# A change to a kernel

A Trainium2 kernel in raw Bass. Each change is traced through the code before it is run; then its result is given, and at the end why.

## The inputs

The reference program's inputs, by name, type and shape:

~~~text
L0_attn_x: float32 [4, 512, 128]
L0_attn_W_dq: float32 [64, 128]
L0_attn_W_uq: float32 [128, 64]
L0_attn_W_dkv: float32 [64, 128]
L0_attn_W_uk: float32 [128, 64]
L0_attn_W_uv: float32 [128, 64]
L0_attn_W_o: float32 [128, 128]
L0_ffn_router_w: float32 [128, 8]
L0_ffn_w0_kernel: float32 [8, 128, 688]
L0_ffn_w1_kernel: float32 [8, 128, 688]
L0_ffn_wo_kernel: float32 [8, 688, 128]
L1_attn_Wq: float32 [128, 128]
L1_attn_Wk: float32 [128, 128]
L1_attn_Wv: float32 [128, 128]
L1_attn_Wo: float32 [128, 128]
L1_attn_bo: float32 [128]
L1_ffn_Wr1: float32 [128, 32]
L1_ffn_br1: float32 [32]
L1_ffn_Wr2: float32 [32, 8]
L1_ffn_br2: float32 [8]
L1_ffn_Ws1: float32 [128, 512]
L1_ffn_bs1: float32 [512]
L1_ffn_Ws2: float32 [512, 128]
L1_ffn_bs2: float32 [128]
L1_ffn_We1: float32 [8, 128, 512]
L1_ffn_be1: float32 [8, 512]
L1_ffn_We2: float32 [8, 512, 128]
L1_ffn_be2: float32 [8, 128]
~~~

## The kernel

This version passes the check below. Parts that the changes do not touch are left out, as marked.

~~~python
from contextlib import ExitStack
import concourse.bass as bass
from concourse import mybir
F32 = mybir.dt.float32
F32R = mybir.dt.float32r
F16 = mybir.dt.float16
U32 = mybir.dt.uint32
I32 = mybir.dt.int32
BF16 = mybir.dt.bfloat16
ALU = mybir.AluOpType
ACT = mybir.ActivationFunctionType
AX = mybir.AxisListType.X
P = 128
BATCH, SEQ, C = 4, 512, 128
TOK = BATCH * SEQ
TILES = TOK // P
QT = SEQ // P
BLOCKS = TOK // 512
EPS = 1e-5
G, E = 8, 8
GTOK = TOK // G
# ... lines 22 to 26 left out
SLOTS = E * CAP
# ... lines 28 to 37 left out
RH = C // 4
# ... lines 39 to 59 left out
HD = C // NH
# ... lines 61 to 74 left out
EARLY = 4 * SLOTS // HID1
SPLIT_ORDER = [("up", e) for e in range(EARLY)] + [("router", 0), ("up", E)] + [("up", e) for e in range(EARLY, E)] + \
# ... lines 77 to 79 left out
CONST_PARTS = [("ident", P), ("upper", P), ("mask_qk", P), ("mask_kq", P), ("rev", E),
               ("q_lo", 1), ("k_lo", 1), ("k_one", 1), ("iota", CAP),
               ("cols", P), ("token", TILES), ("below", E * E), ("e_slots", E), ("spare_slots", E), ("e_id", E),
# ... lines 83 to 88 left out
def constants():
# ... lines 90 to 101 left out
    part("cols")[:] = np.arange(P)
# ... lines 103 to 131 left out
def program(nc, a, const, out):
    ctx = ExitStack()
    with ctx:
# ... lines 135 to 152 left out
        upper_b = sb("upper_b", [P, P], BF16)
        ones_b = sb("ones_b", [P, P], BF16)
# ... lines 155 to 161 left out
        XTH = over("xt_high", "normed", 4 * TOK, [P, TOK], F32R)
# ... lines 163 to 180 left out
        at = [(2 * HID0 + HCH * C) * n for n in range(2)]
# ... lines 182 to 188 left out
        XTL = over("xt_low", "cmb", 0, [P, TOK], F32R)
        wo_h = over("wo_high", "aarena", 4 * EARLY * HID1, [P, 2, HCH, C], F32R)
        w_h = over("w_high", "aarena", 4 * (EARLY * HID1 + 2 * HCH * C), [P, 2, HID0], F32R)
        ei = sb("ei", [P, E, G, CAP])
        eo = sb("eo", [P, G, E, CAP])
        ei_h = over("ei_high", "ei", 0, [P, E, G, CAP], F32R)
# ... lines 195 to 199 left out
        wr1 = sb("wr1", [P, RH])
        wr1_h = sb("wr1_h", [P, RH], F32R)
        wr1_l = sb("wr1_l", [P, RH], F32R)
        br1c = sb("br1c", [RH, 1])
        wr2 = sb("wr2", [RH + 1, E])
# ... lines 205 to 210 left out
        ei_l = over("ei_low", "d1", 0, [P, E, G, CAP], F32R)
# ... lines 212 to 214 left out
        h1 = eo_f[0:RH + 1, 0:TOK]
# ... lines 216 to 236 left out
        m_b = sb("m_b", [P, TILES + 1, E], BF16)
# ... lines 238 to 250 left out
        awk, at = {}, 0
        for n, rows, cols in (("dq", KVL, C), ("uq", C, KVL), ("dkv", KVL, C), ("uk", C, KVL), ("uv", C, KVL),
# ... lines 253 to 255 left out
            awk[n] = eo_f[0:rows, at:at + cols]
            at += cols
# ... lines 258 to 293 left out
        B = [pairs[n // 2][:, n % 2, :] for n in range(8)]
# ... lines 295 to 299 left out
        ranks = experts_of(B[4], TILES * E, TILES + 1)
# ... lines 301 to 311 left out
        ln = sems("ln", "var std xn xt_ps xt xl")
        split_h, split_l, d1_in = sem("split_h"), sem("split_l"), sem("d1_in")
        mx0 = sems("mx0", "xh xlo w_in0 w_in1 wo_in0 wo_in1 wh wl oh ol m1 p1 m1c p2 gates gt cmb ei el hh rest")
        F0 = ("logits shifted ex disp disp_ps up gelu hid down eo eot_ps eot ct_ps ct out x")
        F1 = ("xn_out ones_row h1_ps h1 logits shifted ex m ranked oh table idx spare dlt tanh up silu hi rest_s rest down "
              "sh xg0 xg1 xg2 xt xh xl ys turned taken y_out0 y_out1 sw0 sw1 sw2 yg0 yg1 yg2 yg3 got x")
        AT = ("v_ps v va a_full a_hi a_free mx_ps mx nm_hi nm nm_dma st exp pv os heads")
        MX = "qkv_ps qkv prod made sc_ps sub ex pv_free pv o o_out rows ot_ps ot out_ps x"
        PH = [sems("f0a", F0), sems("at0", AT), sems("f0b", F0),
              sems("f1", F1), sems("at1", MX)]
        PH.append(dict(PH[3]))
        for half, s in enumerate(PH):
            s["half"] = half
            s["split"] = {3: 0, 5: 1}.get(half)
            s["pass"] = {0: 0, 2: 1}.get(half)
            s["pass1"] = {3: 0, 5: 1}.get(half)
        PER1 = dict(xn_out=64, ones_row=1, h1_ps=4, h1=4, logits=1, shifted=1, ex=1, m=1, ranked=1, oh=PAIRS1 // OH_CHUNK, table=1, idx=1,
                    spare=1, dlt=1, tanh=1, up=ICH * UNITS1, silu=ICH * UNITS1, hi=UNITS1 - POOL_UNITS, rest_s=ICH * POOL_UNITS,
                    rest=ICH * (UNITS1 - POOL_UNITS), down=UNITS1, sh=BLOCKS, xg0=320, xg1=320, xg2=320, xt=15, xh=15, xl=15,
                    ys=15, turned=UNITS1, taken=UNITS1, y_out0=128, y_out1=112, sw0=192, sw1=128, sw2=128,
                    yg0=128, yg1=128, yg2=128, yg3=128, got=GROUPS1, x=BLOCKS)
        def n1(s, name, n):
            return n + s["pass1"] * PER1[name]
# ... lines 335 to 337 left out
        def head_products(queries, slot, q0, q1):
            n = q1 - q0
            q4 = queries.rearrange("p (q d) -> p q d", q=n).unsqueeze(3).to_broadcast([P, n, HD, NH])
            k4 = kvT_t[:, slot, 0, :, :].unsqueeze(1).to_broadcast([P, n, HD, NH])
            return prod[:, slot % 2, :].rearrange("p (q d k) -> p q d k", q=NH, d=HD)[:, q0:q1, :, :], q4, k4
        def expert_weights(n):
            which, e = SPLIT_ORDER[n]
            if which == "router":
                return wr1[:, :], wr1_h[:, :], wr1_l[:, :]
# ... lines 347 to 356 left out
        def _(sp):
# ... lines 358 to 375 left out
            sp.dma_start(wr2[0:RH, :], a[f1 + "Wr2"]).then_inc(f1_in, 16)
            sp.dma_start(wr2[RH:RH + 1, :], a[f1 + "br2"].rearrange("(o e) -> o e", o=1)).then_inc(f1_in, 16)
# ... lines 378 to 412 left out
            def mixture1(s):
                for q in range(BLOCKS):
                    sp.wait_ge(ln["xn"], TILES * s["half"] + 4 * q + 4)
# ... lines 416 to 434 left out
                sp.wait_ge(ln["xt_ps"], BLOCKS * (s["half"] + 1))
# ... lines 436 to 465 left out
        def _(pool):
            ch = Chain(pool, pool_self)
            pool.memset(ones_b[:, :], 1.0)
# ... lines 469 to 471 left out
            pool.memset(m_b[:, TILES, :], 0.0).then_inc(zeros_up, 1)
            def token_low(s):
                for q in range(BLOCKS):
                    pool.wait_ge(mx0["xh"], BLOCKS * s["pass"] + q + 1)
                    pool.wait_ge(ln["xt_ps"], BLOCKS * s["half"] + q + 1)
# ... lines 477 to 483 left out
            def low_parts(s):
                def pair(i, last=False):
                    for n in range(2):
# ... lines 487 to 491 left out
                        if n == 0 and s["pass"] == 1:
                            pool.tensor_tensor(u1l[:, bass.ds(i, 1), :], u1[:, bass.ds(i, 1), :],
                                               u1h[:, bass.ds(i, 1), :].bitcast(F32), ALU.subtract).then_inc(split_l, 1)
# ... lines 495 to 499 left out
                                                   ALU.subtract).then_inc(mx0["wl"], 1)
                def gate(t, half):
                    rows = wide_r[:, bass.ds(t, 2), :].bitcast(F32).rearrange("p t (e c) -> p t e c", e=E)
                    dst = cmb[:, 2 * half:2 * half + 2, :].rearrange("p t (e c) -> p t e c", e=E)
                    pool.tensor_tensor(dst, rows, rest[:, bass.ds(t, 2), :].unsqueeze(3).to_broadcast([P, 2, E, CAP]), ALU.mult)\
                        .then_inc(mx0["cmb"], 1)
                pool.wait_ge(mx0["gt"], s["pass"] + 1)
                pool.wait_ge(s["disp_ps"], G)
                if s["pass"] == 1:
                    pool.wait_ge(split_h, EARLY)
                gate(0, 0)
                with pool.Fori(0, E // 2 - 1) as i:
                    pair(i)
                pair(E // 2 - 1, last=True)
            def values(s):
                def fill(b, j):
                    pool.tensor_copy(va[j][:, :, :, 0:HD],
                                     vtok[:, bass.ds(4 * b, 4), 4 * HD * j:4 * HD * (j + 1)]
                                     .rearrange("p t (r d) -> p t r d", r=4)).then_inc(s["va"], 1)
                pool.wait_ge(s["v"], 4)
                for j in range(4):
                    ins = pool.memset(va[j][:, :, :, :], 0.0)
                ch.step(ins)
                for j in range(4):
                    pool.memset(va[j][:, :, :, HD:HD + 1], 1.0)
                for j in range(4):
                    fill(0, j)
                with pool.Fori(0, 3) as i:
                    for j in range(4):
                        pool.wait_ge(s["pv"], 4 * i + j + 1)
                        fill(i + 1, j)
            def mixing(s):
                def products(u, j):
                    pool.wait_ge(s["qkv"], u + 1)
                    if not (isinstance(u, int) and u < 2):
                        pool.wait_ge(s["sc_ps"], u - 1)
                    pool.tensor_tensor(*head_products(q_t[:, j, :], j, NH - POOL_HEADS, NH), ALU.mult).then_inc(s["prod"], 1)
                def weigh(u, j):
                    pool.wait_ge(s["ex"], u + 1)
                    if not (isinstance(u, int) and u < 2):
                        pool.wait_ge(s["pv_free"], u - 1)
                    p4 = pr_t[:, j, :, :].unsqueeze(2).to_broadcast([P, NH, HD, NH])
                    v4 = kvT_t[:, j, 1, :, :].unsqueeze(1).to_broadcast([P, NH, HD, NH])
                    pool.tensor_tensor(pvp[:, j % 2, :].rearrange("p (q d k) -> p q d k", q=NH, d=HD), p4, v4, ALU.mult)\
                        .then_inc(s["pv"], 1)
                def step(u, j, first=False, last=False):
                    if not last:
                        products(u + 1, (j + 1) % 4)
                    if not first:
                        weigh(u - 1, (j + 3) % 4)
                products(0, 0)
                step(0, 0, first=True)
                for u in range(1, 4):
                    step(u, u)
                with pool.Fori(1, BATCH - 1) as i:
                    for n in range(4):
                        step(4 * i + n, n)
                for n in range(4):
# ... lines 558 to 564 stand in the diff
                    full, hi, lo = expert_weights(n)
                    pool.wait_ge(split_h, n + 1)
# ... lines 567 to 576 stand in the diff
                                       hid_h[:, k % RING, :].bitcast(F32), ALU.subtract).then_inc(s["rest_s"], 1)
                pool.wait_ge(s["idx"], n1(s, "idx", 1))
                pool.wait_ge(s["xn_out"], n1(s, "xn_out", 16 * BLOCKS))
                for v in range(STATIC + SPARE):
                    if v >= 3:
                        pool.wait_ge(s["xt"], n1(s, "xt", v - 2))
                    for k in range(4):
                        pool.indirect_dma_start(x_t[:, v % 3, k, :], None, xn_d[:, :],
                                                bass.IndirectOffsetOnAxis(ap=idx_u[:, 4 * TILE_ORDER[v] + k:4 * TILE_ORDER[v] + k + 1],
                                                                          axis=0))\
                            .then_inc(s[f"xg{v % 3}"], 16)
                pool.wait_ge(s["y_out0"], n1(s, "y_out0", 16 * -(-(STATIC + SPARE) // 2)))
                pool.wait_ge(s["y_out1"], n1(s, "y_out1", 16 * ((STATIC + SPARE) // 2)))
                for g in range(GROUPS1):
                    if g >= 4:
                        pool.wait_ge(s["got"], n1(s, "got", g - 3))
                    for n in range(4):
                        col = TILES * (n % 2) + 2 * g + n // 2
                        pool.indirect_dma_start(yk[:, g % 4, n, :], None, y_d[:, :],
                                                bass.IndirectOffsetOnAxis(ap=pos_u[:, col:col + 1], axis=0))\
                            .then_inc(s[f"yg{g % 4}"], 16)
            token_low(PH[0])
            first_low(PH[0])
            low_parts(PH[0])
            values(PH[1])
            token_low(PH[2])
            first_low(PH[2])
            low_parts(PH[2])
            split_weights()
            mixture1(PH[3])
            mixing(PH[4])
            mixture1(PH[5])
        @block.scalar
        def _(act):
            roots = 0
            def norm_std(t0, t1):
                nonlocal roots
                roots += 1
                act.wait_ge(ln["var"], roots)
                act.activation(std[:, t0:t1], std[:, t0:t1], ACT.Sqrt).then_inc(ln["std"], 1)
            def norm(s):
                for q in range(4):
                    act.wait_ge(ln["xt_ps"], BLOCKS * s["half"] + q + 1)
                    dst = XT if s["split"] is None else XTH
                    act.activation(dst[:, 512 * q:512 * q + 512], B[q % 2], ACT.Copy).then_inc(ln["xt"], 1)
            def high_weights(first, last):
                for n in range(first, last):
                    full, hi, _ = expert_weights(n)
                    if n == FIRST_DOWN:
                        act.wait_ge(d1_in, 16 * E1)
                    act.activation(hi, full, ACT.Copy).then_inc(split_h, 1)
            def take(k):
                dst, rows, cols = prepared[k]
                act.wait_ge(prep_ps, k + 1)
                src = B[k % 2][0:rows, 0:cols]
                if k in repeated:
                    src = src.rearrange("p (h d) -> p h d", h=NH).unsqueeze(2).to_broadcast([P, NH, 3, HD])
                act.activation(dst, src, ACT.Copy).then_inc(prep_sb, 1)
            def mixture0(s, first):
                norm(s)
                for q in range(BLOCKS):
                    act.wait_ge(ln["xn"], TILES * s["half"] + 4 * q + 4)
# ... lines 639 to 642 left out
                if not first:
                    act.wait_ge(f1_in, 16 * F1_LOADS)
                    high_weights(0, EARLY)
                if first:
                    act.wait_ge(zeros_up, 1)
                act.wait_ge(mx0["w_in0"], 32 + 16 * E * s["pass"])
                act.activation(w_h[:, :, :], w_f[0], ACT.Copy).then_inc(mx0["wh"], SPLITS0)
                for g in range(G):
                    act.wait_ge(s["disp_ps"], g + 1)
                    act.activation(ei_h[:, :, g, :], DISP_H[g % 2].rearrange("p (e c) -> p e c", e=E), ACT.Copy)
                    act.activation(ei_l[:, :, g, :], DISP_L[g % 2].rearrange("p (e c) -> p e c", e=E), ACT.Copy)\
                       .then_inc(mx0["el"], 1)
                    if first:
                        for k in range(2 * g, min(2 * g + 2, len(prepared))):
                            take(k)
                act.sem_inc(s["eo"], 2)
                def outputs(i, n):
                    act.wait_ge(s["down"], 2 * i + n + 1)
                    act.activation(eo[:, :, bass.ds(2 * i + n, 1), :].rearrange("p g e c -> p g (e c)"),
                                   B[DOWN0[n]].rearrange("p (g c) -> p g c", g=G), ACT.Copy).then_inc(s["eo"], 1)
                def high(c, i, n, first, last):
                    if c < 2:
                        rows, cc = ((HP, slice(0, HCH - 1)), (HSZ[-1], slice(HCH - 1, HCH)))[c]
                        if c == 0:
                            act.wait_ge(mx0[f"wo_in{n}"], 32 * (i + 1) + 16 * E * s["pass"])
                        act.activation(wo_h[0:rows, n, cc, :], wo_s[n][0:rows, cc, :], ACT.Copy).then_inc(mx0["oh"], 1)
                    elif c == 2 and not (first and n == 0):
                        outputs(i if n else i - 1, 1 - n)
                    elif c in SPLIT_AT and not (last and n == 1):
                        if c == min(SPLIT_AT):
                            act.wait_ge(mx0[f"w_in{1 - n}"], 32 * (i + n + 1) + 16 * E * s["pass"])
                        hc = SPLIT_AT[c]
                        act.activation(w_h[:, :, hc], w_f[1 - n][:, :, hc], ACT.Copy).then_inc(mx0["wh"], 1)
                def pair(i, first=False, last=False):
                    for n in range(2):
                        for c in range(HCH):
                            m = HSZ[c]
                            k = 2 * HCH * i + HCH * n + c
                            ring = (HCH * n + c) % RING0
                            act.wait_ge(s["up"], k + 1)
                            act.activation(hid0_f[0:m, ring, :], B[c % 2][0:m, :], ACT.Gelu_apprx_tanh).then_inc(s["gelu"], 1)
                            high(c, i, n, first, last)
                            act.wait_ge(s["hid"], k + 3)
                            act.activation(hid0_h[0:m, ring, :], hid0_f[0:m, ring, :], ACT.Copy).then_inc(mx0["hh"], 1)
                pair(0, first=True)
                with act.Fori(1, E // 2 - 1) as i:
                    pair(i)
                pair(E // 2 - 1, last=True)
                outputs(E // 2 - 1, 1)
                for g in range(G):
                    act.wait_ge(s["eot_ps"], g + 1)
                    act.activation(ei[:, g, :, :].rearrange("p a b -> p (a b)"), B[g % 2], ACT.Copy)\
                       .then_inc(s["eot"], 1)
                    if not first:
                        high_weights(EARLY + 2 * g, min(EARLY + 2 * g + 2, SPLITS))
                    if g % 2 and g > 1:
                        norm_std(4 * (g // 2 - 1), 4 * (g // 2))
                norm_std(TILES - 4, TILES)
            def mixture1(s):
# ... lines 702 to 708 stand in the diff
                def bias(w, c):
                    i = spare_of(w)
                    return be1c[:, static_of(w), c:c + 1] if i is None else be1o[:, i, c:c + 1]
                def hidden(w, c):
                    k = ICH * w + c
                    ring = k % RING
                    act.wait_ge(s["up"], n1(s, "up", k + 1))
                    if w == FIRST_SPARE and c == 0:
                        act.wait_ge(s["spare"], n1(s, "spare", 1))
                    ins = act.activation(hid_f[:, ring, :], B[c], ACT.Silu, bias=bias(w, c))
                    if w < POOL_UNITS or c + 1 < ICH:
                        ins = act.activation(hid_h[:, ring, :], B[c], ACT.Silu, bias=bias(w, c))
                    ins.then_inc(s["silu"], 1)
                def shared(i):
                    act.wait_ge(s["down"], n1(s, "down", i + 1))
                    act.activation(shared_t[:, i, :], B[6 + i % 2], ACT.Identity, bias=be2c[:, E:E1]).then_inc(s["sh"], 1)
                def inputs(w):
                    act.wait_ge(s["xt"], n1(s, "xt", w - BLOCKS + 1))
                    if w - BLOCKS >= 2:
                        act.wait_ge(s["up"], n1(s, "up", ICH * (w - 1)))
                    act.activation(xh[:, w % 2, :], B[4], ACT.Copy).then_inc(s["xh"], 1)
                for w in range(BLOCKS):
                    for c in range(ICH):
                        hidden(w, c)
                    if w > 0:
                        shared(w - 1)
                    if w == 1:
                        act.wait_ge(s["dlt"], n1(s, "dlt", 1))
                        act.activation(e2t[:, :], e2t[:, :], ACT.Tanh, scale=0.25).then_inc(s["tanh"], 1)
                shared(BLOCKS - 1)
                inputs(BLOCKS)
                for w in range(BLOCKS, UNITS1):
                    for c in range(ICH):
                        hidden(w, c)
                        if c == 1 and w + 1 < UNITS1:
                            inputs(w + 1)
                if s["half"] + 1 < len(PH):
                    for q in range(BLOCKS):
                        norm_std(4 * q, 4 * q + 4)
            def attention(s):
                norm(s)
                def hi(n, k):
                    act.wait_ge(s["a_full"], n + 1)
                    if isinstance(n, int) and 2 <= n < 6:
                        act.wait_ge(s["a_free"], n - 1)
                    act.activation(qk_hi[:, k, :], B[projected(n)], ACT.Identity, bias=(K_ONE if k else 0.0)).then_inc(s["a_hi"], 1)
                def max_hi(n, u, j):
                    act.wait_ge(s["a_full"], n + 1)
                    if not (isinstance(u, int) and u == 0):
                        act.wait_ge(s["nm_dma"], 32 * u)
                    act.activation(nm[:, 0, :], B[6][0:4, :], ACT.Identity, scale=-1.0).then_inc(s["nm_hi"], 1)
                def step(u, j, base, do):
                    n = base
                    for x in range(8):
                        kt, rp = x // 2, x % 2
                        q0 = P * kt
                        act.wait_ge(s["st"], 8 * u + x + 1)
                        act.activation(pt[:, kt, 2 * rp:2 * rp + 2, q0:SEQ], pairs[1 + rp][:, :, q0:SEQ],
# ... lines 767 to 840 left out
        def _(dve):
            ch = Chain(dve, vec_self)
            def bc(col, n=E):
                return col.unsqueeze(2).to_broadcast([P, TILES, n])
            def bce(row):
                return row.unsqueeze(1).to_broadcast([P, TILES, E])
            def tables():
# ... lines 848 to 850 left out
                dve.tensor_copy(upper_b[:, :], const_part("upper"))
                dve.tensor_copy(mask_qk_b[:, :], const_part("mask_qk"))
                dve.tensor_copy(mask_kq_b[:, :], const_part("mask_kq")).then_inc(consts_up, 1)
            parts = 0
            def norm_stats(t0, t1):
                nonlocal parts
# ... lines 857 to 862 left out
                parts += 1
                dve.tensor_scalar(std[:, t0:t1], mv[:, t0:t1, 1], EPS, None, ALU.add).then_inc(ln["var"], 1)
            def norm_apply(t0, t1, part):
                dve.wait_ge(ln["std"], part)
                ch.step(dve.reciprocal(rstd[:, t0:t1], std[:, t0:t1]))
                for t in range(t0, t1):
                    dve.tensor_scalar(XN[:, t, :], X[:, t, :], mv[:, t, 0:1], rstd[:, t:t + 1], ALU.subtract, ALU.mult)\
                       .then_inc(ln["xn"], 1)
            def norm(s):
                for q in range(BLOCKS):
                    dve.wait_ge(ln["xt"], BLOCKS * s["half"] + q + 1)
                    cols = slice(512 * q, 512 * q + 512)
                    dve.tensor_tensor(XTL[:, cols], B[q % 2], XTH[:, cols].bitcast(F32), ALU.subtract)\
                       .then_inc(ln["xl"], 1)
            def softmax(s, lps, ex, raw, ready=1):
                dve.wait_ge(s["logits"], ready)
# ... lines 879 to 894 left out
            def mixture0(s, first):
                if first:
                    norm_stats(0, TILES)
                    norm_apply(0, TILES, parts)
# ... lines 899 to 924 left out
                for t in range(TILES):
                    dve.tensor_tensor(wide_r[:, t, :].rearrange("p (e c) -> p e c", e=E),
                                      IOTA.unsqueeze(1).to_broadcast([P, E, CAP]),
                                      place_p[:, t, :].unsqueeze(2).to_broadcast([P, E, CAP]), ALU.is_equal).then_inc(s["disp"], 1)
# ... lines 929 to 947 left out
                for q in range(BLOCKS):
                    add_half(s, q, B[OUT0[q]])
                    if q > 0:
                        norm_apply(4 * q - 4, 4 * q, parts)
                    norm_stats(4 * q, 4 * q + 4)
                norm_apply(TILES - 4, TILES, parts)
# ... lines 954 to 959 left out
            COLS, TOKEN, E_SLOTS, SPARE_SLOTS, E_ID, SPARE_ID = [
                const_part(n) for n in "cols token e_slots spare_slots e_id spare_id".split()]
            BELOW = const_part("below").rearrange("p (e f) -> p e f", f=E)
            def places1(s):
                dve.wait_ge(s["ranked"], n1(s, "ranked", 1))
                count = ranks[:, TILES, :]
# ... lines 966 to 968 left out
                ch.step(dve.tensor_tensor(pre[:, :, :], BELOW, spares[:, :].unsqueeze(1).to_broadcast([P, E, E]), ALU.mult))
                ch.step(dve.tensor_reduce(spare_from[:, :], pre[:, :, :], AX, ALU.add))
                ch.step(dve.scalar_tensor_tensor(spare_off[:, :], spare_from[:, :], float(SLOTS1), SPARE_SLOTS, ALU.mult, ALU.add))
                ch.step(dve.scalar_tensor_tensor(place[:, :, :], ranks[:, 0:TILES, :], float(SLOTS1), bce(spare_off[:, :]),
                                                 ALU.is_ge, ALU.mult))
                ch.step(dve.tensor_tensor(slot, ranks[:, 0:TILES, :], place[:, :, :], ALU.add))
# ... lines 975 to 985 left out
                for n in range(0, PAIRS1, OH_CHUNK):
                    part = slice(n, n + OH_CHUNK)
                    t = n % TILES
                    def each(v, cols):
                        return v.unsqueeze(2).to_broadcast([P, OH_CHUNK, cols])
                    def every(v, cols):
                        return v.unsqueeze(1).to_broadcast([P, OH_CHUNK, cols])
# ... lines 993 to 997 left out
            def spares1(s):
                def row(v):
                    return v.unsqueeze(1).to_broadcast([P, SPARE, E])
                i = SPARE_ID.unsqueeze(2).to_broadcast([P, SPARE, E])
# ... lines 1002 to 1014 left out
            def mixture1(s):
                norm(s)
                softmax(s, logits1, gates_p, gates_p, s["pass1"] + 1)
# ... lines 1018 to 1020 left out
                dve.tensor_tensor(m_b[:, 0:TILES, :], m1[:, :, :], m2[:, :, :], ALU.add).then_inc(s["m"], 1)
# ... lines 1022 to 1088 left out
                more = s["half"] + 1 < len(PH)
                for q in range(BLOCKS):
# ... lines 1091 to 1102 left out
                    if more:
                        if q > 0:
                            norm_apply(4 * q - 4, 4 * q, parts)
                        norm_stats(4 * q, 4 * q + 4)
                if more:
                    norm_apply(TILES - 4, TILES, parts)
            def attention(s):
# ... lines 1110 to 1129 left out
                def heads_out(n, u):
# ... lines 1131 to 1135 left out
                    rec = orec[:, :].unsqueeze(2).to_broadcast([P, 16, HD])
                    dve.tensor_tensor(otmp[:, :, :], o[:, :, 0:HD], rec, ALU.mult).then_inc(s["a_free"], 1)
                def heads_add(n, u, b, j):
                    dve.wait_ge(s["a_free"], n + 1)
                    o4 = otmp[:, :, :].rearrange("p (t r) d -> p t (r d)", r=4)
                    cols = slice(4 * HD * j, 4 * HD * (j + 1))
                    xs = X[:, bass.ds(4 * b, 4), cols]
# ... lines 1143 to 1182 left out
                norm_apply(0, done, parts)
# ... lines 1184 to 1188 left out
                norm_apply(done, TILES, parts)
            def mixing(s):
# ... lines 1191 to 1194 left out
                def divide(u, j):
                    dve.wait_ge(s["pv_free"], u + 1)
                    r3 = hrec[:, j, :].unsqueeze(2).to_broadcast([P, NH, HD])
                    dve.tensor_tensor(o_all[:, bass.ds(u, 1), :].rearrange("p t (q d) -> p (t q) d", q=NH),
                                      pvs[j % 2], r3, ALU.mult).then_inc(s["o"], 1)
                def step(u, j, score=True, exps=True, out=True):
# ... lines 1201 to 1213 left out
                    if exps:
                        ch.need(top_of)
                        m3 = hmax[:, last, :].unsqueeze(2).to_broadcast([P, NH, NH])
# ... lines 1217 to 1243 left out
                norm_apply(0, TILES - 8, parts)
# ... lines 1245 to 1250 left out
                norm_apply(TILES - 8, TILES - 4, parts)
# ... lines 1252 to 1254 left out
                norm_apply(TILES - 4, TILES, parts)
# ... lines 1256 to 1263 left out
        def _(pe):
# ... lines 1265 to 1275 left out
            def give(k):
                need, lhsT, rhs = gives[k]
                _, rows, cols = prepared[k]
                if need > 0:
                    pe.wait_ge(prep_sb, need)
                o = B[k % 2][0:rows, 0:cols]
# ... lines 1282 to 1286 left out
            def norm(s):
                for t in range(TILES):
                    pe.wait_ge(ln["xn"], TILES * s["half"] + t + 1)
                    if t % 4 == 0 and t >= 8:
                        pe.wait_ge(ln["xt"], BLOCKS * s["half"] + t // 4 - 1)
                        if s["split"] is not None:
                            pe.wait_ge(ln["xl"], BLOCKS * s["split"] + t // 4 - 1)
                    ins = pe.transpose(B[(t // 4) % 2][:, P * (t % 4):P * (t % 4) + P], XN[:, t, :], IDENT)
                    if t % 4 == 3:
                        ins.then_inc(ln["xt_ps"], 1)
            def xt_tile(t):
                return XT[:, P * t:P * t + P]
            def parts(out, wh, wl, xh, xl, start=True, stop=True):
                pe.matmul(out, wh, xh, start=start, stop=False)
                pe.matmul(out, wh, xl, start=False, stop=False)
                return pe.matmul(out, wl, xh, start=False, stop=stop)
            def mixture0(s, first):
# ... lines 1304 to 1307 left out
                for t in range(TILES):
                    pe.wait_ge(ln["xt"], BLOCKS * s["half"] + t // 4 + 1)
                    ins = pe.matmul(B[2][:, E * t:E * t + E], xt_tile(t), rw[:, :], start=True, stop=True)
                ins.then_inc(s["logits"], 1)
# ... lines 1312 to 1315 left out
                pe.matmul(ps, upper_b[:, :], m1_b[:, :, :], start=True, stop=False, skip_group_check=True)
                pe.matmul(par(ps, 1), ones_b[:, :], par(m1_b[:, :, :], 0), start=False, stop=True,
                          skip_group_check=True).then_inc(mx0["p1"], 1)
                pe.wait_ge(mx0["m1c"], s["pass"] + 1)
                ps = B[4][:, 0:TILES * E].rearrange("p (t e) -> p t e", e=E)
                pe.matmul(ps, upper_b[:, :], m2_b[:, :, :], start=True, stop=False, skip_group_check=True)
                pe.matmul(par(ps, 1), ones_b[:, :], par(m2_b[:, :, :], 0), start=False, stop=False, skip_group_check=True)
                for k in range(2):
                    for j in range(2):
                        ins = pe.matmul(par(ps, k), ones_b[:, :], par(m1c_b[:, :, :], j), start=False,
                                        stop=(k == 1 and j == 1), skip_group_check=True)
                ins.then_inc(mx0["p2"], 1)
                for g in range(G):
                    if g >= 2:
                        pe.wait_ge(mx0["el"], G * s["pass"] + g - 1)
# ... lines 1331 to 1342 left out
                pe.wait_ge(mx0["el"], G * (s["pass"] + 1))
                def down(i, n, c):
# ... lines 1345 to 1347 left out
                        pe.wait_ge(mx0["ol"], 2 * (E * s["pass"] + 2 * i + n) + 1 + (c > 0))
                    pe.wait_ge(mx0["rest"], HCH * (E * s["pass"] + 2 * i + n) + c + 1)
                    m = HSZ[c]
                    ring = (HCH * n + c) % RING0
                    ins = parts(B[DOWN0[n]], wo_h[0:m, n, c, :], wo_l[n][0:m, c, :], hid0_h[0:m, ring, :], hid0_l[0:m, ring, :],
                                start=(c == 0), stop=(c == HCH - 1))
                    if c == HCH - 1:
                        ins.then_inc(s["down"], 1)
                def pair(i, first=False):
                    for n in range(2):
                        xin = [v[:, bass.ds(2 * i + n, 1), :, :].rearrange("p e g c -> p (e g c)") for v in (ei_h, ei_l)]
                        for c in range(HCH):
                            m = HSZ[c]
                            hc = slice(HP * c, HP * c + m)
                            pe.wait_ge(s["hid"], 2 * HCH * i + HCH * n + c + 1)
                            if c % 2 == 0:
                                pe.wait_ge(mx0["wl"], SPLITS0 * (E * s["pass"] + 2 * i + n) + c // 2 + 1)
                            for k in range(2):
                                ins = parts(B[2 * k + c % 2][0:m, :], w_h[:, k, hc], w_l[n][:, k, hc], *xin)
                            ins.then_inc(s["up"], 1)
                            if c >= 2:
                                down(i, n, c - 2)
                            elif not (first and n == 0):
                                down(i if n else i - 1, 1 - n, HCH + c - 2)
                            if c in TURN:
                                k = TURN.index(c)
                                pe.wait_ge(mx0["cmb"], G * s["pass"] + 2 * i + n + 1)
                                for ep in range(EP):
                                    ins = pe.transpose(B[5 + k][:, P * ep:P * ep + P],
                                                       cmb[:, 2 * n + k, P * ep:P * ep + P], IDENT)
                                ins.then_inc(s["ct_ps"], 1)
                pair(0, first=True)
                with pe.Fori(1, E // 2) as i:
                    pair(i)
                for c in (HCH - 2, HCH - 1):
                    down(E // 2 - 1, 1, c)
                pe.wait_ge(s["eo"], E + 2)
                pe.wait_ge(s["ct"], TILES)
                def slots_turn(g):
                    if g >= 2:
                        pe.wait_ge(s["eot"], g - 1)
                    for ep in range(EP):
                        two = eo[:, g, 2 * ep:2 * ep + 2, :].rearrange("p e c -> p (e c)")
                        ins = pe.transpose(B[g % 2][:, P * ep:P * ep + P], two, IDENT)
                    ins.then_inc(s["eot_ps"], 1)
                slots_turn(0)
                for g in range(G):
                    if g + 1 < G:
                        slots_turn(g + 1)
                    pe.wait_ge(s["eot"], g + 1)
                    for t in (2 * g, 2 * g + 1):
                        for ep in range(EP):
                            ins = pe.matmul(B[OUT0[t // 4]][:, P * (t % 4):P * (t % 4) + P],
                                            wide[:, t, P * ep:P * ep + P],
                                            ei[:, g, :, :].rearrange("p a b -> p (a b)")[:, P * ep:P * ep + P],
                                            start=(ep == 0), stop=(ep == EP - 1))
                        if t % 4 == 3:
# ... lines 1405 to 1410 stand in the diff
                    pe.wait_ge(ln["xl"], BLOCKS * s["split"] + q + 1)
# ... lines 1412 to 1423 stand in the diff
                        return XTH[:, cols], XTL[:, cols]
                    if c == 0:
                        pe.wait_ge(s["xh"], n1(s, "xh", w - BLOCKS + 1))
                        pe.wait_ge(s["xl"], n1(s, "xl", w - BLOCKS + 1))
                    return xh[:, w % 2, :], xl[:, w % 2, :]
                def up(w, c):
                    k = ICH * w + c
                    if w > 0:
                        pe.wait_ge(s["silu"], n1(s, "silu", k - ICH + 1))
                    x2 = inputs(w, c)
                    h = slice(P * c, P * c + P)
                    i = spare_of(w)
                    if i is None:
                        e = static_of(w)
                        wh, wl = u1h[:, e, h], u1l[:, e, h]
                    else:
                        r = i % SPARE_RING
                        if c == 0:
                            pe.wait_ge(s[f"sw{r}"], n1(s, f"sw{r}", 64 * (i // SPARE_RING + 1)))
                        wh, wl = spare_uh[r][:, h], spare_ul[r][:, h]
                    parts(B[c], wh, wl, *x2).then_inc(s["up"], 1)
                def down(w, c):
                    k = ICH * w + c
                    ring = k % RING
                    if c == 0 and w >= 2:
                        if w - 2 < BLOCKS:
                            pe.wait_ge(s["sh"], n1(s, "sh", w - 1))
                        else:
                            pe.wait_ge(s["ys"], n1(s, "ys", w - 1 - BLOCKS))
                    if w < POOL_UNITS:
                        pe.wait_ge(s["rest_s"], n1(s, "rest_s", k + 1))
                    else:
                        pe.wait_ge(s["rest"], n1(s, "rest", k - ICH * POOL_UNITS + 1))
                    if spare_of(w) is None:
                        e = static_of(w)
                        wh, wl = d1h[:, e, c, :], d1l[:, e, c, :]
                    else:
                        r = spare_of(w) % SPARE_RING
                        wh, wl = spare_dh[r][:, c, :], spare_dl[r][:, c, :]
                    ins = parts(B[6 + w % 2], wh, wl, hid_h[:, ring, :], hid_l[:, ring, :], start=(c == 0), stop=(c == ICH - 1))
                    if c == ICH - 1:
                        ins.then_inc(s["down"], 1)
                def turn(w):
                    if w < BLOCKS:
                        pe.wait_ge(s["sh"], n1(s, "sh", w + 1))
                        src = shared_t[:, w, :]
                    else:
                        pe.wait_ge(s["ys"], n1(s, "ys", w - BLOCKS + 1))
                        src = y_s[:, w % 2, :]
                    if w > 0:
                        pe.wait_ge(s["taken"], n1(s, "taken", w))
                    for k in range(4):
                        ins = pe.transpose(B[5][:, P * k:P * k + P], src[:, P * k:P * k + P], IDENT)
                    ins.then_inc(s["turned"], 1)
                def turn_in(w):
                    v = w - BLOCKS
                    pe.wait_ge(s[f"xg{v % 3}"], n1(s, f"xg{v % 3}", 64 * (v // 3 + 1)))
                    if v == 0:
                        pe.wait_ge(s["idx"], n1(s, "idx", 1))
                    else:
                        pe.wait_ge(s["xl"], n1(s, "xl", v))
                    for k in range(4):
                        ins = pe.transpose(B[4][:, P * k:P * k + P], x_t[:, v % 3, k, :], IDENT)
                    ins.then_inc(s["xt"], 1)
# ... lines 1488 to 1503 stand in the diff
                            up(w + 1, c)
                        down(w, c)
                for n in range(PAIRS1):
                    if n % OH_CHUNK == 0:
                        pe.wait_ge(s["oh"], n1(s, "oh", n // OH_CHUNK + 1))
                    ins = pe.matmul(table, oh_b[:, n, :], oh_a[:, n, :], start=(n == 0), stop=(n == PAIRS1 - 1),
                                    skip_group_check=True)
                ins.then_inc(s["table"], 1)
                for w in range(BLOCKS):
                    turn(w)
                pe.wait_ge(split_l, SPLITS)
                turn_in(BLOCKS)
                for c in range(ICH):
                    up(BLOCKS, c)
                    if c == 1:
                        turn_in(BLOCKS + 1)
                for w in range(BLOCKS, UNITS1):
                    for c in range(ICH):
                        if w + 1 < UNITS1:
                            up(w + 1, c)
                        down(w, c)
                        if c == 1 and w + 2 < UNITS1:
                            turn_in(w + 2)
                        if c == 1 and w > BLOCKS:
                            turn(w - 1)
                turn(UNITS1 - 1)
            def busy(n):
                for _ in range(n):
                    pe.matmul(B[7], ident_b[:, :], ident_b[:, :].unsqueeze(1).to_broadcast([P, 4, P]), start=True, stop=True)
            def attention(s):
                norm(s)
                pe.wait_ge(prep_sb, len(gives))
                pe.wait_ge(ln["xt"], BLOCKS * (s["half"] + 1))
                def project(n, b, j, k):
                    if not (isinstance(n, int) and n < 6):
                        pe.wait_ge(s["a_free"], n)
                    w = (wq_rep, wk_rep)[k][:, 4 * j:4 * j + 4, :, :].rearrange("p r s d -> p (r s d)")
                    pe.matmul(B[projected(n)], w, XT[:, bass.ds(SEQ * b, SEQ)], start=True, stop=True).then_inc(s["a_full"], 1)
                def max_rows(n, u, j):
                    pe.wait_ge(s["a_free"], n)
                    pe.wait_ge(s["mx"], NMAX * (u + 1) + 1)
                    for qt in range(QT):
                        ins = pe.transpose(B[6][0:4, P * qt:P * qt + P], mx[:, j % 2, qt, :], IDENT)
                    ins.then_inc(s["a_full"], 1)
                def heads_turn(n, u):
                    pe.wait_ge(s["a_free"], n)
                    pe.wait_ge(s["os"], u + 1)
                    for qt in range(QT):
                        ins = pe.transpose(B[6][:, P * qt:P * qt + P], osb[:, P * qt:P * qt + P], IDENT)
                    ins.then_inc(s["a_full"], 1)
                def rows_mask(u, g):
                    _, blocks = MAXIMA[g]
                    bank = B[g % 2]
                    pe.wait_ge(s["mx"], NMAX * u + g)
                    at = P * blocks[0]
                    for n, _ in enumerate(blocks):
                        pe.matmul(bank[:, at + P * n:at + P * n + P], ident_b[:, :], mask_qk_b[:, :],
                                  start=(n == 0), stop=False, skip_group_check=True)
                def rows_scores(j, g):
# ... lines 1563 to 1566 left out
                    for qt in blocks:
                        hi_k = P * (qt + 1)
                        ins = pe.matmul(bank[:, at:at + hi_k], qs[j][h, P * qt:P * qt + P],
                                        ks[j][h, 0:hi_k], start=False, stop=True, skip_group_check=True)
# ... lines 1571 to 1575 left out
                def scores(u, j, x, beside=None):
# ... lines 1577 to 1580 left out
                    for k in range(2):
                        pe.matmul(pairs[1 + rp][:, k, q0:q0 + P], ident_b[:, :], mask_kq_b[:, :],
                                  start=True, stop=False, skip_group_check=True)
                    if beside is not None:
                        rows_scores(*beside)
                    for k in range(2):
                        r = 2 * rp + k
                        h = slice(32 * r, 32 * r + 32)
                        ins = pe.matmul(pairs[1 + rp][:, k, q0:SEQ], ks[j][h, P * kt:P * kt + P], qs[j][h, q0:SEQ],
                                        start=False, stop=True, skip_group_check=True)
                    ins.then_inc(s["st"], 1)
                def weigh(u, j, kt, q0, q1):
# ... lines 1593 to 1597 left out
                    for r in range(4):
                        ins = pe.matmul(B[7][32 * r:32 * r + 32, q0:q1], va[j][:, kt, r, :], pt[:, kt, r, q0:q1],
                                        start=(kt == 0 and q0 == 0), stop=(kt == QT - 1), skip_group_check=True)
# ... lines 1601 to 1653 left out
            def mixing(s):
# ... lines 1655 to 1668 left out
                def queries(t):
                    pe.wait_ge(ln["xt"], BLOCKS * s["half"] + t // 4 + 1)
# ... lines 1671 to 1721 left out
~~~

## The check

Each version is built for the chip and then run in the instruction-level simulator with its race detector on. The run must end, and the outputs must be finite and agree with the reference within bounds. A version can fail by a data race, a semaphore race, a deadlock, NaN or inf, wrong values, a read of memory that it has not written, or a refusal by the build. The simulator fills memory that was never written with NaN and refuses most reads of bytes that still belong to an earlier tile. The race detector takes semaphore waits and drains, with what follows from them, as order. Queue order serves between TensorE's matmuls and transposes, except in the row-tile case below; on another engine it does not order a compute instruction's write after an earlier compute instruction's read, whatever the distance. It also counts as data races, when nothing orders them, two engines on one PSUM bank and 32-partition quadrant, reads included; two matmuls from different row tiles of one tiling mode into one bank and quadrant; and two Pool instructions in which different Q7 cores both read or both write the same 16 partitions, the cores being counted from each operand's start partition. A wait on an engine's compute instruction covers its earlier compute instructions. Most reads of SBUF or PSUM bytes last written under another tensor's name are refused, padding included.

## Change 1, to the kernel above

~~~diff
--- before.py
+++ after.py
@@ -558,7 +558,6 @@
                     step(12 + n, n, last=(n == 3))
                 weigh(15, 3)
             def bias_row(s):
-                pool.wait_ge(ln["xt"], BLOCKS * s["half"] + 1)
                 pool.memset(h1[RH:RH + 1, :], 1.0).then_inc(s["ones_row"], 1)
             def split_weights():
                 for n in range(EARLY, SPLITS):
@@ -567,10 +566,17 @@
                     if n >= EARLY + 4:
                         q = min((n - EARLY) // 2 - 1, BLOCKS)
                         pool.wait_ge(ln["xn"], TILES * PH[3]["half"] + 4 * q)
+                    if n == EARLY + 6:
+                        pool.wait_ge(PH[2]["eot_ps"], G)
+                        pool.wait_ge(split_l, n)
+                        bias_row(PH[3])
+                        pool.wait_ge(PH[3]["ones_row"], 1)
                     pool.tensor_tensor(lo, full, hi.bitcast(F32), ALU.subtract).then_inc(split_l, 1)
                 pool.wait_ge(split_l, SPLITS)
             def mixture1(s):
-                bias_row(s)
+                if s["pass1"] == 1:
+                    pool.wait_ge(ln["xt"], BLOCKS * s["half"] + 1)
+                    bias_row(s)
                 for k in range(POOL_UNITS * ICH):
                     pool.wait_ge(s["silu"], n1(s, "silu", k + 1))
                     pool.tensor_tensor(hid_l[:, k % RING, :], hid_f[:, k % RING, :],
@@ -702,7 +708,7 @@
                 norm(s)
                 for q in range(BLOCKS):
                     act.wait_ge(s["h1_ps"], n1(s, "h1_ps", q + 1))
-                    act.activation(h1[0:RH, 512 * q:512 * q + 512], B[4 + q % 2][0:RH, :], ACT.Relu,
+                    act.activation(h1[0:RH, 512 * q:512 * q + 512], B[6 + q % 2][0:RH, :], ACT.Relu,
                                    bias=br1c[:, 0:1]).then_inc(s["h1"], 1)
                 act.wait_ge(s["shifted"], n1(s, "shifted", 1))
                 act.activation(gates_p, lg[:, :, :], ACT.Exp).then_inc(s["ex"], 1)
@@ -1405,6 +1411,13 @@
                             ins.then_inc(s["out"], 1)
             def mixture1(s):
                 norm(s)
+                def logits(q):
+                    if q == 0:
+                        pe.wait_ge(s["ones_row"], n1(s, "ones_row", 1))
+                    pe.wait_ge(s["h1"], n1(s, "h1", q + 1))
+                    for t in range(4 * q, 4 * q + 4):
+                        ins = pe.matmul(B[4][:, E * t:E * t + E], h1[:, P * t:P * t + P], wr2[:, :], start=True, stop=True)
+                    return ins
                 pe.wait_ge(split_l, EARLY + 1)
                 for q in range(BLOCKS):
                     pe.wait_ge(ln["xt"], BLOCKS * s["half"] + q + 1)
@@ -1412,12 +1425,10 @@
                     if q >= 2:
                         pe.wait_ge(s["h1"], n1(s, "h1", q - 1))
                     cols = slice(512 * q, 512 * q + 512)
-                    parts(B[4 + q % 2][0:RH, :], wr1_h[:, :], wr1_l[:, :], XTH[:, cols], XTL[:, cols]).then_inc(s["h1_ps"], 1)
-                pe.wait_ge(s["ones_row"], n1(s, "ones_row", 1))
-                pe.wait_ge(s["h1"], n1(s, "h1", BLOCKS))
-                for t in range(TILES):
-                    ins = pe.matmul(B[4][:, E * t:E * t + E], h1[:, P * t:P * t + P], wr2[:, :], start=True, stop=True)
-                ins.then_inc(s["logits"], 1)
+                    parts(B[6 + q % 2][0:RH, :], wr1_h[:, :], wr1_l[:, :], XTH[:, cols], XTL[:, cols]).then_inc(s["h1_ps"], 1)
+                    if q > 0:
+                        logits(q - 1)
+                logits(BLOCKS - 1).then_inc(s["logits"], 1)
                 def inputs(w, c):
                     if w < BLOCKS:
                         cols = slice(512 * w, 512 * w + 512)
@@ -1488,16 +1499,19 @@
                 pe.wait_ge(split_l, FIRST_DOWN + 1)
                 for c in range(ICH):
                     up(0, c)
+                def rank():
+                    pe.wait_ge(s["m"], n1(s, "m", 1))
+                    pe.matmul(ranks, upper_b[:, :], m_b[:, :, :], start=True, stop=False, skip_group_check=True)
+                    for t in range(TILES):
+                        later = m_b[:, t, :].unsqueeze(1).to_broadcast([P, TILES - t, E])
+                        ins = pe.matmul(ranks[:, t + 1:TILES + 1, :], ones_b[:, :], later, start=False, stop=(t == TILES - 1),
+                                        skip_group_check=True)
+                    ins.then_inc(s["ranked"], 1)
                 for c in range(ICH):
                     up(1, c)
+                    if c == 2:
+                        rank()
                     down(0, c)
-                pe.wait_ge(s["m"], n1(s, "m", 1))
-                pe.matmul(ranks, upper_b[:, :], m_b[:, :, :], start=True, stop=False, skip_group_check=True)
-                for t in range(TILES):
-                    later = m_b[:, t, :].unsqueeze(1).to_broadcast([P, TILES - t, E])
-                    ins = pe.matmul(ranks[:, t + 1:TILES + 1, :], ones_b[:, :], later, start=False, stop=(t == TILES - 1),
-                                    skip_group_check=True)
-                ins.then_inc(s["ranked"], 1)
                 for w in range(1, BLOCKS):
                     for c in range(ICH):
                         if w + 1 < BLOCKS:
~~~

### Trace

1. Hunks in order.
 - `bias_row` loses its `ln["xt"]` wait. It writes `h1[RH:RH + 1, :]`, with RH = 32, so partition 32 of `eo_f`.
 - `split_weights` gains, at n = EARLY + 6, waits on `PH[2]["eot_ps"]` and `split_l`, the memset for PH[3], and a wait on `ones_row`.
 - Pool `mixture1` calls `bias_row` only for pass 1, with the old wait in front.
 - ACT reads h1_ps from B[6 + q % 2] instead of B[4 + q % 2].
 - PE gets `logits(q)` into B[4], interleaved one block behind the h1_ps products, which move to B[6]/B[7].
 - PE `rank()` moves from after the whole of `down(0, c)` to between `up(1, 2)` and `down(0, 2)`. It touches B[4], `m` and `ranked`.

2. Early memset: are the old contents of row 32 still needed? `h1 = eo_f[0:RH + 1, 0:TOK]` shares bytes with `eo`. In PH[2] ACT writes `eo` in `outputs` and PE reads it in `slots_turn(g)`, whose last transpose per g increments `eot_ps`. G = 8, so `pool.wait_ge(PH[2]["eot_ps"], G)` is met only by g = 7, the last reader. PE waited `pe.wait_ge(s["eo"], E + 2)` before any of those reads, so the ACT writes are also ordered before the memset. The `awk` slices of `eo_f` belong to the weight preparation that ACT's `take` drains in the first pass. Among the printed lines, the next writer of this area is ACT with rows 0:32 only, so row 32 survives. The closing line is the `eot_ps` wait.

3. Pool against Pool: does a one-partition memset starting at partition 32 clash with neighbours? The check counts cores from the start partition, so core 0 writes partition 32 here, while a [P, ...] operand has core 2 there. The Trainium skill's GPSIMD page says consecutive Pool instructions are no barrier between cores. In front stands `pool.wait_ge(split_l, n)`.
 - The count at that wait: pass 1 of `low_parts` increments once per pair for n == 0. That is E // 2 = 4 trips, matching `u1l[:, bass.ds(i, 1), :]` for the early experts (EARLY = 4 on this reading; HID1 and CAP are left out).
 - Splits EARLY..EARLY + 5 add six, so the count is exactly EARLY + 6 = n when the wait stands. It is met only when all of them have finished.
 - Behind stands `pool.wait_ge(PH[3]["ones_row"], 1)`, before the next `tensor_tensor`. Both sides are ordered.

4. Does the new Pool wait close a cycle? At n = EARLY + 6, q = min(6 // 2 - 1, 4) = 2, so Pool already waited for `xn` ≥ 48 + 8 = 56. The new wait needs `slots_turn(7)`.
 - `slots_turn(7)` needs `eot` ≥ 6, from ACT trip g = 5.
 - ACT trips 0..5 run `high_weights(EARLY + 2g, ...)`, with no wait on Pool except what SP may put behind `d1_in`. SP's waits are left out. All of `d1_in` (16·E1) is consumed at n = FIRST_DOWN = 10: nine ups and a router precede it. That is ACT trip 3, and Pool's split 10 already had to follow it through `split_h`.
 - ACT's `norm_std` waits on DVE `var`. DVE waits on PE `out`, and PE waits on `eot`.
 No printed link returns to `split_l` beyond 10 or to `ones_row`. PE first asks for those in `mixture1(PH[3])`, after the transposes of PH[2]. No cycle is visible.

5. The second pass. PH[5] is a copy of PH[3]'s semaphores. `ones_row` reaches 1 in `split_weights` and 2 from `bias_row(PH[5])`. PE asks for n1(1) = 1 and then 2. Could 2 come early? Only `if s["pass1"] == 1` produces it.
 - In PH[5] the memset follows Pool's `weigh(15, 3)`. `ln["xt"]` ≥ 21 stands behind PE transposes of all of XN (at least the first tiles), so the question is whether the product was consumed. The PE `norm(s)` is entirely queued after mixing, and the old position had the same wait directly before the memset, so the chain pv → pv_free → o → x → xn → xt is the ordering. For the first block alone (xn of tiles 0..3) this chain might not cover unit 15. However, ACT's `norm` at q = 0 needs PE's `xt_ps`, and the PE queue position after `mixing` covers the out-products that precede it; those of unit 15 need `o` of unit 15. The DVE division that gives it follows `pv_free`, hence `pv`. This closes by the PE order stated in the check.
 - Afterwards, Pool's first `tensor_tensor` waits `silu` ≥ n1(1). That comes after ACT's wait on up(0, 0), which PE issues after `logits(0)` waited on `ones_row`.
 - The PE reads of row 32 from PH[3] are long finished.

6. B[6] and B[7] for h1_ps: is any earlier reader still active? PE runs `norm(s)` first, which waits `ln["xn"]` up to TILES * half + 16.
 - For PH[3] this is 64, from `norm_apply(TILES - 4, TILES, parts)` after the last `add_half`. DVE's reads of every B[OUT0[q]] are therefore done, whatever OUT0 holds. ACT's reads of DOWN0 ended before `eo` ≥ E + 2.
 - For PH[5], xn = 96 likewise follows the last DVE evacuation of mixing.
 Within the loop:
 - q = 0 writes B[6].
 - q = 1 writes B[7], then `logits(0)` waits h1 ≥ 1.
 - q = 2 waits h1 ≥ 1, so ACT has left B[6].
 - q = 3 waits h1 ≥ 2, so B[7] is free.
 Next use: `down(0, 0)` writes B[6] and down(1, ·) B[7]. Both come after `logits(BLOCKS - 1)` waited h1 ≥ 4, so ACT's last read of both banks is done. ACT's source index was changed to match.

7. `logits` in B[4]: `E * t` for t = 0..15 fills columns 0..127. Each product has start=True and a single contraction of 33 rows. The PSUM page says a start clears bits over the bank, not data, so earlier logits remain and nothing accumulates on them. No other engine reads B[4] until the increment on t = 15, which PE order places last. The accumulation groups in B[6]/B[7] are complete inside `parts` and lie in other banks. `h1` columns P·t of block q are written before h1 ≥ q + 1. With t in 4q..4q + 3 that is columns 512q..512q + 511, an exact match. Row 32 is waited for at q == 0. `wr2` is ordered by f1_in → ACT `high_weights` → split_h → Pool → `split_l` ≥ EARLY + 1, which still precedes the loop.

8. `rank()` at c == 2: does it wait for something behind it? `m` comes from DVE after softmax, which needs `logits` and ACT's `ex`. ACT computes `ex` before `hidden(0, 0)`, and up(1, 0..2) already require silu 1..3. Printed DVE lines up to `m` need no `down`; 1018–1020 are left out, but they stood before `m` when up(0) and up(1) were the only later PE work, and softmax has no use for a `down`. No deadlock appears.

9. Bank conflicts of `rank()`: `ranks` is B[4], columns 128..263. `up` uses B[0..3] (ICH = 4), `down(0)` has an open group in B[6]. A start in B[4] cannot clear bits of B[6]. DVE read the logits before it incremented `m`. The start=True product covers all 17 slots and is followed only by accumulations, with nothing between them.

10. Did anyone use `ranked` as proof that down(0) had finished? ACT's `shared(0)` waits `down` itself. The order of the `up` and `down` products among themselves is unchanged; up(1, 3) still follows down(0, 2), so hid slots are as safe as before. DVE's `places1` works on rank tables, not on `hid` or B[6]. B[5] for `turn` is merely used less now. This closes for the printed lines.

11. Weighing. Every moved read or write has an explicit order. The riskiest access is the early memset on `eo`'s row 32 among Pool's splits. It is closed by `pool.wait_ge(PH[2]["eot_ps"], G)`, `pool.wait_ge(split_l, n)` and the `ones_row` wait. The remaining doubt is in omitted lines: another alias on `eo`, or an SP wait. The forecast is that the version passes.

Verdict before the run: it passes the check (chance of passing: 87 in 100).

### Result

The version passed the check. It also gave the right result on a Trainium2 chip.

## Why change 1 passed

A near version failed with a data race:

~~~text
RaceCondition: Serialization hazard (Pool instruction with Q7 core 2 writing SBUF partitions 32-47 then Pool instruction with Q7 core 0 writing SBUF partitions 32-47): the earlier instruction is Pool instruction #144 and engine Pool is only synchronized with Pool instructions through #138 when the current instruction issues; two Q7 cores both reading, or both writing, the same 16 SBUF partitions at the same time can corrupt data and hang the Pool engine (seen on trn2 hardware). Make the Pool engine wait for the earlier instruction's completion before it issues the current one.
Earlier instruction:
[cut]
~~~

From that version to this one:

~~~diff
--- before.py
+++ after.py
@@ -569,5 +569,7 @@
                     if n == EARLY + 6:
                         pool.wait_ge(PH[2]["eot_ps"], G)
+                        pool.wait_ge(split_l, n)
                         bias_row(PH[3])
+                        pool.wait_ge(PH[3]["ones_row"], 1)
                     pool.tensor_tensor(lo, full, hi.bitcast(F32), ALU.subtract).then_inc(split_l, 1)
                 pool.wait_ge(split_l, SPLITS)
~~~

The change places a one-partition memset of `h1[RH:RH + 1, :]`, with RH = C // 4 = 32, among Pool's weight splits. Counted from its start partition, core 0 writes partition 32. The full-height subtractions around it have core 2 on partitions 32-47. The rule comes from the message: two Q7 cores both writing the same 16 partitions must be separated by a wait for the earlier instruction's completion. The Trainium skill's GPSIMD page adds that consecutive Pool instructions are no barrier between cores.

The near version lacked both waits. Its message pairs core 2 writing, then core 0 writing, on partitions 32-47, with Pool synchronized only through #138 while the earlier instruction is #144. That is likely a split subtraction just before the memset.

`pool.wait_ge(split_l, n)` waits for the early splits' four increments plus six from the loop, which is n = EARLY + 6, so all earlier splits are complete. `pool.wait_ge(PH[3]["ones_row"], 1)` guards the opposite order, memset then the next subtraction. No run shows that wait missing alone.

The old contents of the row are safe through `pool.wait_ge(PH[2]["eot_ps"], G)`, met only after PE's eighth group of transposes of `eo`. The move to B[6]/B[7] holds because `logits(BLOCKS - 1)` waits for `h1` = 4 of the pass before `down(0, 0)` writes B[6].

The trace in hindsight. The forecast was right. Step 3 decided it: it named core 0 against core 2 and both waits. The near version's message confirms the pair of cores and the order in which core 2 writes first, which is the order that the wait before the memset guards.

Step 5 is false in "stands behind PE transposes of all of XN": `ln["xt"]` ≥ 21 needs only block 0, tiles 0 to 3; its own parenthesis half corrects this.

Step 8 is false in "up(0) and up(1) were the only later PE work": before the change all four `down(0, c)` also stood ahead of the wait for `m`.

Steps 4, 5, 6 and 8 rested partly on left-out lines of SP, mixing and DVE, and step 3 on EARLY = 4. The pass settles, for the simulator, the doubts about another user of `eo` and about a cycle.

To carry over. When a Pool instruction that starts at a nonzero partition is moved among full-height Pool instructions, map its Q7 cores from its own start partition, and check for a completion wait both before it and after it.
